# A change to a kernel

A Trainium2 kernel in raw Bass. Each change is traced through the code before it is run; then its result is given, and at the end why.

## The inputs

From the reference program:

~~~python
kernel_name = 'mk_sandwich_d2_jaxref_r8_6951f2'
~~~

The reference program's inputs, by name, type and shape:

~~~text
L0_attn_x: float32 [16, 512, 128]
L0_attn_A: float32 [128]
L0_attn_B: float32 [128, 128]
L0_attn_W: float32 [128, 128]
L0_attn_b: float32 [128]
L0_ffn_n1_w: float32 [128]
L0_ffn_n2_w: float32 [128]
L0_ffn_wq: float32 [128, 128]
L0_ffn_wk: float32 [128, 128]
L0_ffn_wv: float32 [128, 128]
L0_ffn_wo: float32 [128, 128]
L0_ffn_qn_w: float32 [8]
L0_ffn_kn_w: float32 [8]
L0_ffn_gate_w: float32 [4, 128]
L0_ffn_e0_up: float32 [256, 128]
L0_ffn_e0_down: float32 [128, 256]
L0_ffn_e1_w1: float32 [256, 128]
L0_ffn_e1_w2: float32 [256, 128]
L0_ffn_e1_down: float32 [128, 256]
L0_ffn_e2_l1: float32 [256, 128]
L0_ffn_e2_l2: float32 [256, 256]
L0_ffn_e2_l3: float32 [256, 256]
L0_ffn_e2_l4: float32 [128, 256]
L0_ffn_e3_down: float32 [128, 128]
L0_ffn_e3_up: float32 [256, 128]
L0_ffn_e3_out: float32 [128, 256]
L1_attn_Wa_w: float32 [32, 128]
L1_attn_Wa_b: float32 [32]
L1_attn_log_gamma: float32 []
L1_attn_WB_w: float32 [32, 128]
L1_attn_WB_b: float32 [32]
L1_attn_WC_w: float32 [128, 32]
L1_attn_WC_b: float32 [128]
L1_attn_D_skip: float32 [128]
L1_attn_ln_w: float32 [128]
L1_attn_ln_b: float32 [128]
L1_ffn_w_gate: int32 [384, 128]
L1_ffn_w_up: int32 [384, 128]
L1_ffn_w_down: int32 [128, 384]
~~~

## The kernel

This version passes the check below. Parts that the changes do not touch are left out, as marked.

~~~python
import math
from contextlib import ExitStack
import numpy as np
import concourse.bass as bass
from concourse import mybir
F32 = mybir.dt.float32
BF16 = mybir.dt.bfloat16
I32 = mybir.dt.int32
ALU = mybir.AluOpType
ACT = mybir.ActivationFunctionType
AX = mybir.AxisListType
P = 128
B, T, D = 16, 512, 128
NT = T // P
# ... lines 15 to 17 left out
HEADS, HD = 16, 8
PAIRS = HEADS // 2
# ... lines 20 to 22 left out
STATE = 32
FREQS = STATE // 2
SLOTS = 6
# ... lines 26 to 35 left out
def constant_table():
# ... lines 37 to 41 left out
    row = np.arange(P)
# ... lines 43 to 45 left out
    turn = 2 * np.pi * ((n * f) % STATE) / STATE
# ... lines 47 to 52 left out
    for half in range(2):
        for j in range(4):
            rows, cols = slice(STATE * j, STATE * (j + 1)), slice(FREQS * (4 * half + j), FREQS * (4 * half + j + 1))
# ... lines 56 to 64 left out
def pipeline(eng, depth, *stages, unroll=2):
    lead = -(-(depth + 1) // unroll) * unroll
    def peeled(step):
        for s, work in stages:
            if 0 <= step - s < B:
                work((step - s) // unroll, (step - s) % unroll)
    for step in range(lead):
        peeled(step)
    with eng.Fori(0, (B - lead) // unroll) as i:
        for n in range(unroll):
            for s, work in stages:
                p = (n - s) % unroll
                work(i + (lead + n - s - p) // unroll, p)
    for step in range(B, B + depth - 1):
        peeled(step)
def counted(n):
    return max(n, 0) if isinstance(n, int) else n
def in_twos(eng, first, second):
    first(0, 0)
    with eng.Fori(0, B // 2 - 1) as i:
# ... lines 85 to 88 left out
    last = B // 2 - 1
# ... lines 90 to 92 left out
def tiles(buf, b):
    return buf[:, bass.ds(b * NT, NT), :]
def per_tile(stat):
    return stat.unsqueeze(2).to_broadcast([P, NT, D])
def layer_stats(nc, dve, src, stats, moments):
    for t in range(NT):
        nc.vector.bn_stats(stats[:, t, :], src[:, t, :])
# ... lines 100 to 103 left out
def build(nc, io):
    with ExitStack() as whole:
        def sb(name, shape, dt=F32, ctx=whole):
            return ctx.enter_context(nc.sbuf_tensor(name, shape, dt))
# ... lines 108 to 110 left out
        ident = const[:, COLS["ident"][0]:COLS["ident"][1]]
        minus_half = sb("minus_half", [P, 16])
        bank = [whole.enter_context(nc.psum_tensor(f"bank{n}", [P, 512], F32)) for n in range(8)]
        stack = nc.dram_tensor("qk_parts", (B, 3, 2, P, T), BF16, kind="Internal").ap()
        values = nc.dram_tensor("v_ones", (B, P, NT * HEADS * (HD + 1)), F32, kind="Internal").ap()
        common = dict(scratch=(stack, values), nc=nc, io=io, X=X, XL=XL, const=const, ident=ident, minus_half=minus_half, bank=bank)
        for phase in PHASES:
            with ExitStack() as ctx:
                phase(ctx=ctx, sb=lambda name, shape, dt=F32, ctx=ctx: sb(name, shape, dt, ctx),
                      sem=lambda name, ctx=ctx: ctx.enter_context(nc.semaphore(name)), **common)
def const_part(const, name, rows=P):
    return const[0:rows, COLS[name][0]:COLS[name][1]]
def bcast_rows(ap, n=P):
    return ap.rearrange("(a n) -> a n", a=1).to_broadcast([n, ap.shape[0]])
def column(ap):
    return ap.rearrange("(n a) -> n a", a=1)
def first_layer(nc, io, X, XL, const, ident, minus_half, bank, ctx, sb, sem, scratch):
    BT, WT = sb("s1_BT", [P, P]), sb("s1_WT", [P, P])
    Acol, Arow = sb("s1_A", [P, 1]), sb("s1_Abc", [P, T])
# ... lines 130 to 134 left out
    xT, h = sb("s1_xT", [P, 2, T]), sb("s1_h", [P, 2, T])
    loaded, x_in = sem("s1_loaded"), [sem(f"s1_x{n}") for n in range(4)]
# ... lines 137 to 143 left out
    STAGES, PEELED = 5, 6
    with nc.Block() as block:
        @block.sync
        def _(sp):
            sp.dma_start(const[:, :], io["consts"][:, :]).then_inc(loaded, 16)
            for n in range(4):
                sp.dma_start(X[:, n * PIECE:(n + 1) * PIECE, :], x_dram[:, n * PIECE:(n + 1) * PIECE, :]).then_inc(x_in[n], 16)
                if n == 0:
                    sp.dma_start(BT[:, :], io["BT"][:, :]).then_inc(loaded, 16)
                    sp.dma_start(WT[:, :], io["WT"][:, :]).then_inc(loaded, 16)
                    sp.dma_start(Acol[:, :], column(io["A"])).then_inc(loaded, 16)
                    for t in range(NT):
                        sp.dma_start(bias[:, t * D:(t + 1) * D], io["b"].rearrange("(a f) -> a f", a=1)).then_inc(loaded, 16)
        @block.vector
        def _(dve):
            nc.vector.memset(ones[:, :], 1.0)
            nc.vector.memset(minus_half[:, :], -0.5).then_inc(filled, 1)
            dve.wait_ge(loaded, LOADS)
            nc.vector.tensor_copy(Arow[:, :], Acol[:, :].to_broadcast([P, T]))
            def x_stats(i, p):
                b = 2 * i + p
                if isinstance(b, int):
# ... lines 166 to 172 left out
            def normalise(i, p):
# ... lines 174 to 176 left out
                for t in range(NT):
                    last = nc.vector.tensor_scalar(xl[:, p, t, :], X[:, b * NT + t, :], moments[:, p, 0, t, 0:1],
                                                   rstd[:, p, 0, t:t + 1], ALU.subtract, ALU.mult)
# ... lines 180 to 192 left out
            def normalise_y(i, p):
# ... lines 194 to 196 left out
                for t in range(NT):
                    last = nc.vector.tensor_scalar(z[:, p, t, :], y_bank[p][:, t * P:(t + 1) * P], moments[:, p, 1, t, 0:1],
                                                   rstd[:, p, 1, t:t + 1], ALU.subtract, ALU.mult)
                last.then_inc(z_ready, 1)
                dve.drain()
            pipeline(dve, STAGES, (4, normalise_y), (0, x_stats), (1, normalise), (3, y_stats), (2, scan))
        @block.gpsimd
        def _(pool):
# ... lines 205 to 215 left out
            pipeline(pool, STAGES, (4, add), (0, invert_x), (3, invert_y))
        @block.scalar
        def _(act):
# ... lines 219 to 223 left out
            pipeline(act, STAGES, (1, copy_xT))
        @block.tensor
        def _(pe):
            pe.wait_ge(loaded, LOADS)
            pe.wait_ge(filled, 1)
            def turn(i, p):
# ... lines 230 to 232 left out
                for t in range(NT):
                    last = nc.tensor.transpose(xT_bank[p][:, t * P:(t + 1) * P], xl[:, p, t, :], ident)
                last.then_inc(turned, 1)
            def project(i, p):
# ... lines 237 to 247 left out
                                            start=False, stop=(t == NT - 1))
                last.then_inc(y_ready, 1)
            pipeline(pe, STAGES, (3, output), (2, project), (1, turn))
# ... lines 251 to 257 stand in the diff
    ve, rstd = sb("q_ve", [P, 2, 2, NT]), sb("q_rstd", [P, 2, 2, NT])
    h, hT = sb("q_h", [P, 2, NT, D]), sb("q_hT", [P, 2, T])
    sq, rroot, qn, rest = sb("q_sq", [P, 2, 2, T]), sb("q_rroot", [P, 2, 2, T]), sb("q_qn", [P, 2, 2, T]), sb("q_rest", [P, 2, 2, T])
    parts = sb("q_parts", [P, 2, 3, 2, T], BF16)
    v1 = sb("q_v1", [P, 2, NT, HEADS, HD + 1])
    loaded, filled = sem("q_loaded"), sem("q_filled")
# ... lines 264 to 270 left out
    stack, values = scratch
    with nc.Block() as block:
        @block.sync
        def _(sp):
            for dst, name in ((Wq, "WqT"), (Wk, "WkT"), (Wv, "WvT")):
                sp.dma_start(dst[:, :], io[name][:, :]).then_inc(loaded, 16)
            for n, name in enumerate(("n1_w", "qn_w", "kn_w")):
                sp.dma_start(cols[:, n:n + 1], column(io[name])).then_inc(loaded, 16)
            def store_v(i, p):
                b = 2 * i + p
                sp.wait_ge(v1_ready, b + 1)
                sp.dma_start(values[bass.ds(b, 1), :, :].rearrange("a p n -> (a p) n"),
                             v1[:, p, :, :, :].rearrange("p t h d -> p (t h d)")).then_inc(v_stored[p], 16)
            def store(i, p):
                b = 2 * i + p
# ... lines 286 to 292 stand in the diff
        def _(dve):
            nc.vector.memset(cols[:, 3:4], RMS_EPS)
            nc.vector.memset(v1[:, :, :, :, HD:HD + 1].rearrange("p a t h d -> p (a t h) d"), 1.0).then_inc(filled, 1)
            dve.wait_ge(loaded, 96)
            def x_stats(i, p):
# ... lines 298 to 302 left out
            def normalise(i, p):
# ... lines 304 to 306 left out
                for t in range(NT):
                    nc.vector.tensor_scalar(XL[:, b * NT + t, :], X[:, b * NT + t, :], moments[:, p, t, 0:1], rstd[:, p, 0, t:t + 1],
                                            ALU.subtract, ALU.mult)
                    last = nc.vector.tensor_scalar(h[:, p, t, :], X[:, b * NT + t, :], moments[:, p, t, 0:1], rstd[:, p, 1, t:t + 1],
                                                   ALU.subtract, ALU.mult)
                last.then_inc(h_ready, 1)
                dve.drain()
            def norm(i, p):
# ... lines 315 to 318 left out
                                               ALU.mult).then_inc(qn_ready, 1)
            def leave(i, p):
                b = 2 * i + p
# ... lines 322 to 328 stand in the diff
                pool.wait_ge(var1, 2 * i + p + 1)
                nc.gpsimd.tensor_tensor(rstd[:, p, :, :], ve[:, p, :, :], minus_half[:, 0:2 * NT].rearrange("p (a t) -> p a t", a=2),
                                        ALU.pow).then_inc(rstd1, 1)
            def low(i, p):
# ... lines 333 to 339 stand in the diff
            act.wait_ge(filled, 1)
            def copy_hT(i, p):
                b = 2 * i + p
# ... lines 343 to 345 left out
            def squares(i, p):
# ... lines 347 to 353 left out
                nc.scalar.activation(v1[:, p, :, :, 0:HD], v_bank[:, :].rearrange("p (t h d) -> p t h d", t=NT, h=HEADS),
                                     ACT.Copy).then_inc(v1_ready, 1)
            def roots(i, p):
# ... lines 357 to 363 left out
            def high(i, p):
                act.wait_ge(qn_ready, 2 * i + p + 1)
                act.wait_ge(stored[p], 16 * i)
                nc.scalar.activation(parts[:, p, 0, :, :], qn[:, p, :, :], ACT.Copy).then_inc(high_ready, 1)
# ... lines 368 to 374 stand in the diff
            def turn(i, p):
                b = 2 * i + p
                pe.wait_ge(h_ready, b + 1)
                pe.wait_ge(hT_ready, b)
                for t in range(NT):
                    last = nc.tensor.transpose(hT_bank[:, t * P:(t + 1) * P], h[:, p, t, :], ident)
                last.then_inc(turned, 1)
            def project(i, p):
# ... lines 383 to 391 left out
            def means(i, p):
                b = 2 * i + p
                pe.wait_ge(sq_ready, b + 1)
                pe.wait_ge(rroot_ready, b)
# ... lines 396 to 402 stand in the diff
GROUPS = HEADS // GROUP
SCORES = UNITS * GROUPS
LAST_OF_TILE = {max(k for k, u in enumerate(SCORE_UNITS) if u[0] == kt): kt for kt in range(NT)}
def order_of_work():
    for g in range(GROUPS):
        for k in range(UNITS):
# ... lines 409 to 414 left out
            if g and k == 8:
                yield "turn", g - 1, 0
# ... lines 417 to 420 left out
            if g == 2 and k == 6:
                yield "shift", 0, 0
    yield "values", 3, 2
    yield "values", 3, 3
    yield "turn", 3, 0
    yield "project", 0, 0
    yield "shift", 1, 0
def attention_layer(nc, io, X, XL, const, ident, minus_half, bank, ctx, sb, sem, scratch):
    stack, values = scratch
    Q, K = sb("a_Q", [P, 2, PAIRS, T], BF16), sb("a_K", [P, 2, 2, PAIRS, T], BF16)
    V = sb("a_V", [P, 2, NT, HEADS, HD + 1])
    Wo = sb("a_Wo", [P, WIDE])
    identb, maskb = sb("a_identb", [P, P], BF16), sb("a_maskb", [P, P], BF16)
# ... lines 434 to 444 stand in the diff
    max_ready, max_taken, nparts_ready, shift_turned = sem("a_max_ready"), sem("a_max_taken"), sem("a_nparts"), sem("a_shift_turned")
    shift_copied, shift_in = sem("a_shift_copied"), [sem("a_shift_in0"), sem("a_shift_in1")]
    pv_done, outT_ready, turned, ao_ready = sem("a_pv_done"), sem("a_outT_ready"), sem("a_turned"), sem("a_ao_ready")
    ao_turned, aoT_ready, wo_ready, wo_taken = sem("a_ao_turned"), sem("a_aoT_ready"), sem("a_wo_ready"), sem("a_wo_taken")
    pool_tick = sem("a_pool_tick")
    score_bank, max_bank, pv_bank, turn_bank, misc_bank = bank[0:3], bank[3:5], bank[5], bank[6], bank[7]
    SCALE = float(HD) ** -0.5
    n_pv = GROUPS * NT
    def stack_count(b, p):
        return ((b + p) // 2 + 1) * 192 if isinstance(b, int) else (b - p) * 96 + 192 * (p + 1)
    def v_count(b, p):
        return (b // 2 + 1) * 16 if isinstance(b, int) else (b - p) * 8 + 16
    def run(eng, step):
        for g in range(GROUPS):
            for k in range(UNITS):
                step("max", g, k, -1, 1)
            if g == 1:
                step("shift", 0, 0, -1, 1)
        step("shift", 1, 0, -1, 1)
        with eng.Fori(0, B // 2 - 1) as i:
            for p in range(2):
                for kind, g, k in order_of_work():
                    step(kind, g, k, 2 * i + p, p)
        for b in (B - 2, B - 1):
# ... lines 469 to 515 stand in the diff
                    for x, j in enumerate(heads):
                        h = GROUP * g + j
                        last = nc.tensor.matmul(score_bank[n % 3][:, x * wide:(x + 1) * wide], K[0:SHIFTED, p, h % 2, h // 2, kt * P:(kt + 1) * P],
                                                Q[0:SHIFTED, p, h // 2, kt * P:T], start=True, stop=True)
                    last.then_inc(score_ready, 1)
                if kind == "max":
                    n = g * UNITS + k
                    qt, heads = MAX_UNITS[k]
                    if k == 0 and g % 2 == 0:
                        pe.wait_ge(stacked[mp][g // 2], stack_count(b, p))
                    pe.wait_ge(max_taken, m * SCORES + max(n - 1, 0))
                    wide = P * (qt + 1)
                    for x, j in enumerate(heads):
                        h = GROUP * g + j
                        at = x * wide
                        nc.tensor.matmul(max_bank[n % 2][:, at:at + wide], Q[0:ROWS, mp, h // 2, qt * P:(qt + 1) * P],
                                         K[0:ROWS, mp, h % 2, h // 2, 0:wide], start=True, stop=False)
                        last = nc.tensor.matmul(max_bank[n % 2][:, at + wide - P:at + wide], identb[:, :], maskb[:, :],
                                                start=False, stop=True)
                    last.then_inc(max_ready, 1)
                if kind == "values":
# ... lines 537 to 542 left out
                    for j in range(GROUP):
                        last = nc.tensor.matmul(pv_bank[32 * j:32 * j + HD + 1, kt * P:T], V[:, p, kt, GROUP * g + j, :], E[kt][:, j, :],
                                                start=(kt == 0), stop=(kt == NT - 1))
                    last.then_inc(pv_done, 1)
                if kind == "turn":
# ... lines 548 to 552 left out
                    for t in range(NT):
                        last = nc.tensor.transpose(turn_bank[:, t * P:(t + 1) * P], outT[:, t * P:(t + 1) * P], ident)
                    last.then_inc(turned, 1)
                if kind == "project":
                    pe.wait_ge(ao_ready, (b + 1) * GROUPS)
                    for t in range(NT):
                        last = nc.tensor.transpose(turn_bank[:, t * P:(t + 1) * P], ao[:, t, :], ident)
                    last.then_inc(ao_turned, 1)
                    pe.wait_ge(aoT_ready, b + 1)
                    pe.wait_ge(shift_copied, 2 * m if isinstance(b, int) and m == B else 2 * m + 1)
# ... lines 563 to 566 left out
                if kind == "shift":
                    pe.wait_ge(nparts_ready, 2 * m + g + 1)
                    if g == 0:
                        pe.wait_ge(shift_copied, 2 * m)
                    elif isinstance(b, int) and b < 0:
                        pe.wait_ge(shift_copied, 1)
                    else:
                        pe.wait_ge(wo_taken, b + 1)
                    for t in range(NT):
                        last = nc.tensor.transpose(misc_bank[0:24, t * P:(t + 1) * P], nparts[:, t, :, :, :].rearrange("p a r c -> p (a r c)"), ident)
                    last.then_inc(shift_turned, 1)
# ... lines 578 to 584 stand in the diff
                    n = g * UNITS + k
                    kt, heads = SCORE_UNITS[k]
                    act.wait_ge(score_ready, b * SCORES + n + 1)
                    if g:
                        act.wait_ge(pv_done, b * n_pv + (g - 1) * NT + kt + 1)
                    wide = T - P * kt
                    nc.scalar.activation(E[kt][:, heads[0]:heads[-1] + 1, :],
                                         score_bank[n % 3][:, 0:len(heads) * wide].rearrange("p (h q) -> p h q", q=wide),
                                         ACT.Exp, scale=SCALE).then_inc(exp_done, 1)
                if kind == "values" and k == NT - 1:
                    act.wait_ge(pv_done, b * n_pv + g * NT + NT)
                    act.wait_ge(turned, b * GROUPS + g)
                    nc.scalar.activation(outT[:, :], pv_bank[:, :], ACT.Copy).then_inc(outT_ready, 1)
                if kind == "project":
                    act.wait_ge(ao_turned, b + 1)
# ... lines 600 to 629 stand in the diff
                if kind == "max":
                    n = g * UNITS + k
                    qt, heads = MAX_UNITS[k]
                    dve.wait_ge(max_ready, m * SCORES + n + 1)
                    if k == 0:
                        dve.wait_ge(nparts_ready, 2 * m)
                    wide, h0, nh = P * (qt + 1), GROUP * g + heads[0], len(heads)
                    src = max_bank[n % 2][:, 0:nh * wide].rearrange("p (h q) -> p h q", q=wide)
# ... lines 638 to 641 left out
                    else:
                        dst = neg[:, qt, :, h0 // 2:h0 // 2 + 2].rearrange("p r a -> p a r")
                        src = src.rearrange("p (a r) q -> p a r q", r=2)
                    nc.vector.tensor_reduce(out=dst, in_=src, axis=AX.X, op=ALU.max, negate=True).then_inc(max_taken, 1)
                if kind == "turn":
                    dve.wait_ge(turned, b * GROUPS + g + 1)
                    o = turn_bank[:, :].rearrange("p (n c) -> p n c", c=32)
                    nc.vector.reciprocal(inv[:, :], o[:, :, HD])
                    dve.drain()
                    nc.vector.tensor_tensor(ao[:, :, 32 * g:32 * g + 32].rearrange("p t (j d) -> p t j d", d=HD),
                                            o[:, :, 0:HD].rearrange("p (t j) d -> p t j d", t=NT),
                                            inv[:, :].rearrange("p (t j) -> p t j", t=NT).unsqueeze(3).to_broadcast([P, NT, GROUP, HD]),
                                            ALU.mult).then_inc(ao_ready, 1)
                    dve.drain()
                if kind == "project":
                    dve.wait_ge(wo_ready, b + 1)
                    dst = XL[:, bass.ds(b * NT, NT), MASKED:D]
                    nc.vector.tensor_tensor(dst, misc_bank[:, 0:NT * WIDE].rearrange("p (t f) -> p t f", t=NT), dst, ALU.add).then_inc(wo_taken, 1)
# ... lines 660 to 666 stand in the diff
                    kt = LAST_OF_TILE[k]
                    pool.wait_ge(exp_done, b * SCORES + g * UNITS + k + 1)
                    pool.sem_inc(pool_tick, 1)
                    nc.gpsimd.affine_select(out=E[kt][:, :, 0:P], in_=E[kt][:, :, 0:P], compare_op=ALU.is_ge, fill=0.0, base=0,
                                            pattern=[[0, GROUP], [1, P]], channel_multiplier=-1).then_inc(kept, 1)
                if kind == "max" and g % 2 == 1 and k == UNITS - 1:
                    hf = g // 2
                    pool.wait_ge(max_taken, m * SCORES + (g + 1) * UNITS)
                    pool.wait_ge(shift_turned, 2 * m + hf)
                    pool.sem_inc(pool_tick, 1)
# ... lines 677 to 689 stand in the diff
HC2 = 2
MOE_ORDER = [("up", "e0u", "x", 1, 2), ("up", "e1a", "x", 1, 2), ("up", "e1b", "x", 1, 2), ("up", "e2a", "x", 1, 2),
             ("out", 0), ("up", "e3a", "x", 1, 1), ("up", "e2b", "G1", 2, 2), ("out", 1), ("up", "e3b", "G3", 1, 2),
# ... lines 693 to 695 left out
MOE_TO = {"e0u": "H0", "e1a": "S1", "e1b": "H1", "e2a": "G1", "e3a": "G3", "e2b": "G2", "e3b": "H3", "e2c": "G4"}
MOE_LAST = {0: "H0", 1: "H1", 2: "G4", 3: "H3"}
def expert_layer(nc, io, X, XL, const, ident, minus_half, bank, ctx, sb, sem, scratch):
    STAGES = 6
# ... lines 700 to 708 left out
    xfT = sb("e_xfT", [P, 2, T])
    hid = {name: sb(f"e_{name}", [P, 1 if name == "G3" else HC2, T]) for name in ("H0", "S1", "H1", "G1", "G2", "G3", "G4", "H3")}
    euler = sb("e_euler", [P, NT * EXPERTS])
    lg, part, pr, tv = (sb(f"e_{x}", [P, NT, EXPERTS]) for x in ("lg", "part", "pr", "tv"))
    top, cmp1, cmp2 = sb("e_top", [P, NT]), sb("e_cmp1", [P, NT, EXPERTS, EXPERTS]), sb("e_cmp2", [P, NT, EXPERTS, EXPERTS])
    wts = sb("e_wts", [P, NT, EXPERTS])
    loaded, filled = sem("e_loaded"), sem("e_filled")
# ... lines 716 to 724 left out
    def up_free(eng, n, b):
# ... lines 726 to 728 left out
        if name == "e1b":
            eng.wait_ge(mul_done, b + 1)
        else:
            eng.wait_ge(act_done, b * n_act + act_at[name] + 1)
    def made(eng, name, b):
        if name == "H1":
            eng.wait_ge(mul_done, b + 1)
        elif name != "x":
            src = [k for k, v in MOE_TO.items() if v == name][0]
            eng.wait_ge(act_done, b * n_act + act_at[src] + 1)
    with nc.Block() as block:
        @block.sync
        def _(sp):
            for name, w in W.items():
                sp.dma_start(w[:, :, :], io[name + "T"].rearrange("(c p) f -> p c f", p=P)).then_inc(loaded, 16)
            for e in range(EXPERTS):
                n = 1 if io[f"d{e}T"].shape[0] == P else 2
                sp.dma_start(down[:, e, 0:n, :], io[f"d{e}T"].rearrange("(c p) f -> p c f", p=P)).then_inc(loaded, 16)
            sp.dma_start(gate[:, :], io["gateT"][:, :]).then_inc(loaded, 16)
            sp.dma_start(n2w[:, :], column(io["n2_w"])).then_inc(loaded, 16)
        @block.tensor
        def _(pe):
            pe.wait_ge(loaded, LOADS)
            def turn(i, p):
# ... lines 753 to 755 left out
                for t in range(NT):
                    last = nc.tensor.transpose(xT_bank[:, t * P:(t + 1) * P], xf[:, p, t, :], ident)
# ... lines 758 to 766 left out
            def experts(i, p, steps):
                b = 2 * i + p
                for step in steps:
                    if step[0] == "up":
                        _, name, src, n_in, n_chunks = step
                        n = up_at[name]
                        up_free(pe, n, b)
                        made(pe, src, b)
                        for c in range(n_chunks):
                            for k in range(n_in):
                                rhs = xfT[:, p, :] if src == "x" else hid[src][:, k, :]
# ... lines 778 to 792 left out
            pipeline(pe, STAGES, (3, lambda i, p: experts(i, p, MOE_ORDER[:half])), (2, score),
                     (3, lambda i, p: experts(i, p, MOE_ORDER[half:])), (1, turn))
        @block.scalar
        def _(act):
            act.wait_ge(loaded, LOADS)
# ... lines 798 to 815 left out
            pipeline(act, STAGES, (3, functions), (1, copy_xfT))
        @block.gpsimd
        def _(pool):
# ... lines 819 to 823 left out
            def exponentials(i, p):
                pool.wait_ge(diff_ready, 2 * i + p + 1)
                nc.gpsimd.tensor_tensor(pr[:, :, :].rearrange("p t e -> p (t e)"), euler[:, :],
                                        part[:, :, :].rearrange("p t e -> p (t e)"), ALU.pow).then_inc(exp_ready, 1)
# ... lines 828 to 834 left out
            pipeline(pool, STAGES, (5, add), (0, invert_x), (2, exponentials), (4, invert_y))
        @block.vector
        def _(dve):
# ... lines 838 to 852 left out
            def differences(i, p):
# ... lines 854 to 857 left out
                nc.vector.tensor_scalar(part[:, :, :], raw, 0.0, -FMAX, ALU.min, ALU.max).then_inc(logits_taken, 1)
                dve.drain()
                nc.vector.tensor_tensor(lg[:, :, :], lg[:, :, :], part[:, :, :], ALU.add)
# ... lines 861 to 863 left out
                nc.vector.tensor_tensor(part[:, :, :], lg[:, :, :], top[:, :].unsqueeze(2).to_broadcast([P, NT, EXPERTS]),
                                        ALU.subtract).then_inc(diff_ready, 1)
                dve.drain()
            def weights(i, p):
# ... lines 868 to 872 left out
                nc.vector.tensor_tensor(pr[:, :, :], pr[:, :, :], top[:, :].unsqueeze(2).to_broadcast([P, NT, EXPERTS]), ALU.mult)
                dve.drain()
                full = [P, NT, EXPERTS, EXPERTS]
                mine, other = pr[:, :, :].unsqueeze(3).to_broadcast(full), pr[:, :, :].unsqueeze(2).to_broadcast(full)
# ... lines 877 to 879 left out
                nc.vector.tensor_tensor(cmp1[:, :, :, :], cmp1[:, :, :, :], earlier.unsqueeze(1).to_broadcast(full), ALU.mult)
# ... lines 881 to 893 left out
                nc.vector.tensor_tensor(wts[:, :, :], tv[:, :, :], top[:, :].unsqueeze(2).to_broadcast([P, NT, EXPERTS]), ALU.mult)
# ... lines 895 to 915 left out
            def normalise_y(i, p):
# ... lines 917 to 919 left out
                for t in range(NT):
                    last = nc.vector.tensor_scalar(z[:, p, t, :], XL[:, b * NT + t, :], moments2[:, p, t, 0:1], rstd[:, p, 1, t:t + 1],
                                                   ALU.subtract, ALU.mult)
                last.then_inc(z_ready, 1)
                dve.drain()
            pipeline(dve, STAGES, (3, weights), (3, multiply), (3, lambda i, p: combine(i, p, 0)), (5, normalise_y), (0, f_stats),
# ... lines 926 to 928 left out
CHUNKS = T // CHUNK
SETS = 2
def spectral_layer(nc, io, X, XL, const, ident, minus_half, bank, ctx, sb, sem, scratch):
# ... lines 932 to 936 left out
    xn, xnT = sb("s3_xn", [P, 2, NT, D]), sb("s3_xnT", [P, 2, T])
    a_in, u_in = sb("s3_a", [P, 4, T]), sb("s3_u", [P, 4, T])
    A = sb("s3_A", [P, 2, SETS, T])
    HP = sb("s3_HP", [P, 4, SETS * CHUNKS, CHUNK])
    squares, mag = sb("s3_squares", [P, 2, SETS, T]), sb("s3_mag", [P, SETS, T])
    An, Un, Hn, gn = (sb(f"s3_{x}", [8, SETS, T]) for x in ("An", "Un", "Hn", "gn"))
    two = sb("s3_two", [P, 1])
    by, ends = sb("s3_by", [P, 3, 4, SETS * CHUNKS]), sb("s3_ends", [P, 2, 4, SETS * CHUNKS])
    loaded, gamma_ready = sem("s3_loaded"), sem("s3_gamma")
# ... lines 946 to 949 left out
    with nc.Block() as block:
        @block.sync
        def _(sp):
            sp.dma_start(WaT[:, :], io["WaT"][:, :]).then_inc(loaded, 16)
            sp.dma_start(WBT[:, :], io["WBT"][:, :]).then_inc(loaded, 16)
            sp.dma_start(WCT[:, :], io["WCT4"][:, :]).then_inc(loaded, 16)
            for n, name in enumerate(("ln_w", "ln_b", "Wa_b4", "WB_b4")):
                sp.dma_start(cols[:, n:n + 1], column(io[name])).then_inc(loaded, 16)
            sp.dma_start(cols[:, 4:5], io["log_gamma"].rearrange("(a n) -> a n", a=1).to_broadcast([P, 1])).then_inc(loaded, 16)
            sp.dma_start(skip_w[:, :], bcast_rows(io["D_skip"])).then_inc(loaded, 16)
            for t in range(NT):
                sp.dma_start(out_b[:, t * D:(t + 1) * D], bcast_rows(io["WC_b"])).then_inc(loaded, 16)
        @block.vector
        def _(dve):
            dve.wait_ge(gamma_ready, 1)
            def x_stats(i, p):
# ... lines 966 to 971 left out
            def normalise(i, p):
# ... lines 973 to 975 left out
                for t in range(NT):
                    nc.vector.tensor_scalar(XL[:, b * NT + t, :], X[:, b * NT + t, :], moments[:, q, t, 0:1], rstd[:, q, 0, t:t + 1],
                                            ALU.subtract, ALU.mult)
                    last = nc.vector.tensor_scalar(xn[:, q, t, :], X[:, b * NT + t, :], moments[:, q, t, 0:1], rstd[:, q, 1, t:t + 1],
                                                   ALU.subtract, ALU.mult)
                last.then_inc(xn_ready, 1)
                dve.drain()
            def times_gamma(i, p):
# ... lines 984 to 990 stand in the diff
                q = p % 2
# ... lines 992 to 998 stand in the diff
            nc.scalar.activation(cols[:, 5:6], cols[:, 4:5], ACT.Sigmoid).then_inc(gamma_ready, 1)
            def copy_xnT(i, p):
                b = 4 * i + p
                act.wait_ge(turned, b + 1)
                act.wait_ge(au_ready, counted(b - 1))
                nc.scalar.activation(xnT[:, p % 2, :], xnT_bank[:, :], ACT.Identity, scale=cols[:, 0:1], bias=cols[:, 1:2]).then_inc(xnT_ready, 1)
            def take(i, p):
                if p == 3:
# ... lines 1007 to 1013 stand in the diff
            def turn(i, p):
                b = 4 * i + p
                pe.wait_ge(xn_ready, b + 1)
                pe.wait_ge(xnT_ready, b)
                for t in range(NT):
                    last = nc.tensor.transpose(xnT_bank[:, t * P:(t + 1) * P], xn[:, p % 2, t, :], ident)
                last.then_inc(turned, 1)
            def project(i, p):
                pe.wait_ge(xnT_ready, 4 * i + p + 1)
                pe.wait_ge(au_taken, i)
# ... lines 1024 to 1030 stand in the diff
    ny = const_part(const, "dft_ny")
    hp_h = HP[:, :, :, :].rearrange("p (c k) m s -> p c k (m s)", c=2)
    with nc.Block() as block:
        @block.tensor
        def _(pe):
            for n, (src, mat) in enumerate(((a_in, re), (a_in, im), (u_in, re), (u_in, im))):
                for s in range(SETS):
                    for half in range(2):
                        last = nc.tensor.matmul(bank[2 * n + s][:, :], mat[:, half * P:(half + 1) * P], src[:, 2 * s + half, :],
                                                start=(half == 0), stop=(half == 1))
                    last.then_inc(spec_ready, 1)
            for n, src in enumerate((a_in, u_in)):
                for s in range(SETS):
                    pe.wait_ge(spec_taken, 2 * n + s + 1)
                    for half in range(2):
                        last = nc.tensor.matmul(bank[2 * n + s][0:8, :], ny[:, half * 8:half * 8 + 8], src[:, 2 * s + half, :],
# ... lines 1047 to 1049 left out
        def _(act):
            for n in range(4):
                for s in range(SETS):
                    act.wait_ge(spec_ready, 2 * n + s + 1)
                    dst = A[:, n % 2, s, :] if n < 2 else hp_h[:, n % 2, 0, s * T:(s + 1) * T]
                    nc.scalar.activation(dst, bank[2 * n + s][:, :], ACT.Copy).then_inc(spec_taken, 1)
                if n == 1:
                    act.drain()
                    nc.scalar.activation(squares[:, :, :, :], A[:, :, :, :], ACT.Square).then_inc(squared, 1)
# ... lines 1059 to 1065 left out
            nc.scalar.activation(mag[:, :, :], squares[:, 0, :, :], ACT.Sqrt).then_inc(mag_ready, 1)
# ... lines 1067 to 1070 left out
        def _(dve):
# ... lines 1072 to 1075 left out
            nc.vector.tensor_tensor(squares[:, 0, :, :], squares[:, 0, :, :], squares[:, 1, :, :], ALU.add).then_inc(mag2_ready, 1)
# ... lines 1077 to 1090 left out
            def times(dst, left_re, left_im, right):
# ... lines 1092 to 1094 left out
                nc.vector.tensor_tensor(dst[2][:, 0:2], dst[0][:, 0:2], dst[1][:, 2:4], ALU.subtract)
# ... lines 1096 to 1100 left out
            for s in range(1, CHUNK):
                times((by_re, by_im, step), Am[:, 0, :, s].unsqueeze(1).to_broadcast([P, 4, M]),
                      Am[:, 1, :, s].unsqueeze(1).to_broadcast([P, 4, M]), HP[:, :, :, s - 1])
# ... lines 1104 to 1108 left out
            while d < CHUNKS:
# ... lines 1110 to 1112 left out
                for s in range(SETS):
                    w = [x[:, :, s, :] for x in v]
                    times(w, cur[:, 1, s, d:].unsqueeze(1).to_broadcast([P, 4, n]),
                          cur[:, 3, s, d:].unsqueeze(1).to_broadcast([P, 4, n]), cur[:, :, s, 0:n])
# ... lines 1117 to 1122 left out
            flat = squares[:, :, :, :].rearrange("p c s (k t) -> p c s k t", t=CHUNK)
# ... lines 1124 to 1126 left out
            for c in range(2):
                for half, (x, y) in enumerate(((1, 2 * c), (3, 2 - 2 * c))):
                    nc.vector.tensor_tensor(flat[:, half, :, 1:, :], hp5[:, x, :, 1:, :],
                                            carry[:, y, :, 0:n].unsqueeze(3).to_broadcast([P, SETS, n, CHUNK]), ALU.mult)
                dve.drain()
                nc.vector.tensor_tensor(flat[:, 0, :, 1:, :], flat[:, 0, :, 1:, :], flat[:, 1, :, 1:, :],
                                        ALU.subtract if c == 0 else ALU.add)
# ... lines 1134 to 1136 left out
    hT = sb("s3_hT", [P, 2, T])
# ... lines 1138 to 1143 left out
    with nc.Block() as block:
        @block.tensor
        def _(pe):
            def states(i, p):
                half = p // 4
                if p % 4 == 0:
                    lhs = slice(half * P, (half + 1) * P)
                    pe.wait_ge(h_taken, counted(2 * i + half - 1))
                    nc.tensor.matmul(h_bank[half][:, :], ire[:, lhs], hp_h[:, 0, 0, bass.ds(i * T, T)], start=True, stop=False)
                    nc.tensor.matmul(h_bank[half][:, :], iim[:, lhs], hp_h[:, 1, 0, bass.ds(i * T, T)], start=False, stop=False)
                    nc.tensor.matmul(h_bank[half][:, :], iny[:, lhs], Hn[:, i, :], start=False, stop=True).then_inc(h_ready, 1)
            def output(i, p):
# ... lines 1156 to 1158 left out
                rows = slice(STATE * j, STATE * (j + 1))
                row = slice(STATE * j, STATE * j + 1)
                nc.tensor.matmul(y_bank[p % 2][:, :], ones[row, :], out_b[row, :], start=True, stop=False)
                for t in range(NT):
                    last = nc.tensor.matmul(y_bank[p % 2][:, t * P:(t + 1) * P], hT[rows, half, t * P:(t + 1) * P], WCT[rows, :],
                                            start=False, stop=(t == NT - 1))
                last.then_inc(y_ready, 1)
            pipeline(pe, 4, (1, output), (0, states), unroll=8)
        @block.scalar
        def _(act):
            def take(i, p):
# ... lines 1170 to 1174 left out
            pipeline(act, 4, (0, take), unroll=8)
        @block.gpsimd
        def _(pool):
            def skips(i, p):
                b = 8 * i + p
                pool.wait_ge(y_taken, counted(b - 1))
                nc.gpsimd.tensor_tensor(skip[:, p % 2, :, :], tiles(XL, b), skip_w[:, :].unsqueeze(1).to_broadcast([P, NT, D]),
                                        ALU.mult).then_inc(skip_ready, 1)
            def invert(i, p):
# ... lines 1184 to 1189 left out
            pipeline(pool, 4, (0, skips), (2, invert), (3, add), unroll=8)
        @block.vector
        def _(dve):
# ... lines 1193 to 1202 left out
            def normalise_y(i, p):
# ... lines 1204 to 1206 left out
                for t in range(NT):
                    last = nc.vector.tensor_scalar(z[:, q, t, :], y[:, q, t, :], moments2[:, q, t, 0:1], rstd[:, q, 1, t:t + 1],
                                                   ALU.subtract, ALU.mult)
# ... lines 1210 to 1212 left out
def swiglu_layer(nc, io, X, XL, const, ident, minus_half, bank, ctx, sb, sem, scratch):
    HC = HIDDEN // P
    STAGES = 6
# ... lines 1216 to 1223 left out
    loaded, scaled = sem("s4_loaded"), sem("s4_scaled")
# ... lines 1225 to 1231 left out
    with nc.Block() as block:
        @block.sync
        def _(sp):
            sp.dma_start(raw[:, 0, :], io["w_gateT"][:, :]).then_inc(loaded, 16)
            sp.dma_start(raw[:, 1, :], io["w_upT"][:, :]).then_inc(loaded, 16)
            sp.dma_start(raw[:, 2, :].rearrange("p (c f) -> p c f", c=HC),
                         io["w_downT"].rearrange("(c p) f -> p c f", p=P)).then_inc(loaded, 16)
            with sp.Fori(0, B) as b:
                sp.wait_ge(added, b + 1)
                sp.dma_start(out_dram[:, bass.ds(b * NT, NT), :], tiles(X, b)).then_inc(stored, 16)
            sp.wait_ge(stored, 16 * B)
        @block.vector
        def _(dve):
            dve.wait_ge(loaded, 48)
# ... lines 1246 to 1250 left out
            def x_stats(i, p):
# ... lines 1252 to 1255 left out
            def normalise(i, p):
# ... lines 1257 to 1320 left out
        def _(pe):
            pe.wait_ge(scaled, 1)
            def turn(i, p):
# ... lines 1324 to 1354 left out
def load_only(nc, io, X, XL, const, ident, minus_half, bank, ctx, sb, sem, scratch):
# ... lines 1356 to 1365 left out
def store_only(nc, io, X, XL, const, ident, minus_half, bank, ctx, sb, sem, scratch):
# ... lines 1367 to 1410 left out
~~~

## The check

Each version is built for the chip and then run in the instruction-level simulator with its race detector on. The run must end, and the outputs must be finite and agree with the reference within bounds. A version can fail by a data race, a semaphore race, a deadlock, NaN or inf, wrong values, a read of memory that it has not written, or a refusal by the build. The simulator fills memory that was never written with NaN and refuses most reads of bytes that still belong to an earlier tile. The race detector takes semaphore waits and drains, with what follows from them, as order. Queue order serves between TensorE's matmuls and transposes, except in the row-tile case below; on another engine it does not order a compute instruction's write after an earlier compute instruction's read, whatever the distance. It also counts as data races, when nothing orders them, two engines on one PSUM bank and 32-partition quadrant, reads included; two matmuls from different row tiles of one tiling mode into one bank and quadrant; and two Pool instructions in which different Q7 cores both read or both write the same 16 partitions, the cores being counted from each operand's start partition. A wait on an engine's compute instruction covers its earlier compute instructions. Most reads of SBUF or PSUM bytes last written under another tensor's name are refused, padding included.

## Change 1, to the kernel above

~~~diff
--- before.py
+++ after.py
@@ -251,7 +251,7 @@
 ROWS = SLOTS * HD * 2
 SHIFTED = ROWS + 6
 def qkv_layer(nc, io, X, XL, const, ident, minus_half, bank, ctx, sb, sem, scratch):
-    STAGES = 6
+    STAGES = 7
     Wq, Wk, Wv = sb("q_Wq", [P, D]), sb("q_Wk", [P, D]), sb("q_Wv", [P, D])
     cols = sb("q_cols", [P, 4])
     stats, moments = sb("q_stats", [P, NT, 6]), sb("q_moments", [P, 2, NT, 2])
@@ -286,7 +286,7 @@
                 sp.wait_ge(low_ready, b + 1)
                 sp.dma_start(stack[bass.ds(b, 1), :, :, :, :].rearrange("a c k r n -> (a r) c k n"),
                              parts[:, p, :, :, :]).then_inc(stored[p], 16)
-            pipeline(sp, STAGES, (5, store), (3, store_v))
+            pipeline(sp, STAGES, (6, store), (4, store_v))
             for s in stored + v_stored:
                 sp.wait_ge(s, B // 2 * 16)
         @block.vector
@@ -322,7 +322,7 @@
                 dve.wait_ge(high_ready, b + 1)
                 dve.wait_ge(low_ready, counted(b - 1))
                 nc.vector.tensor_tensor(rest[:, p, :, :], qn[:, p, :, :], parts[:, p, 0, :, :], ALU.subtract).then_inc(rest_ready, 1)
-            pipeline(dve, STAGES, (1, normalise), (4, leave), (0, x_stats), (3, norm))
+            pipeline(dve, STAGES, (2, normalise), (4, norm), (0, x_stats), (5, leave))
         @block.gpsimd
         def _(pool):
             def invert(i, p):
@@ -333,7 +333,7 @@
                 b = 2 * i + p
                 pool.wait_ge(mid_ready, b + 1)
                 nc.gpsimd.tensor_tensor(parts[:, p, 2, :, :], rest[:, p, :, :], parts[:, p, 1, :, :], ALU.subtract).then_inc(low_ready, 1)
-            pipeline(pool, STAGES, (0, invert), (5, low))
+            pipeline(pool, STAGES, (6, low), (0, invert))
         @block.scalar
         def _(act):
             act.wait_ge(loaded, 96)
@@ -368,7 +368,7 @@
             def mid(i, p):
                 act.wait_ge(rest_ready, 2 * i + p + 1)
                 nc.scalar.activation(parts[:, p, 1, :, :], rest[:, p, :, :], ACT.Copy).then_inc(mid_ready, 1)
-            pipeline(act, STAGES, (5, mid), (4, high), (3, roots), (2, squares), (1, copy_hT))
+            pipeline(act, STAGES, (6, mid), (4, roots), (3, squares), (5, high), (2, copy_hT))
         @block.tensor
         def _(pe):
             pe.wait_ge(loaded, 96)
@@ -396,7 +396,7 @@
                 for n in range(2):
                     last = nc.tensor.matmul(mean_bank[n][:, :], headmean, sq[:, p, n, :], start=True, stop=True)
                 last.then_inc(mean_ready, 1)
-            pipeline(pe, STAGES, (3, means), (2, project), (1, turn))
+            pipeline(pe, STAGES, (4, means), (3, project), (2, turn))
 SCORE_UNITS = [(0, (h,)) for h in range(4)] + [(1, (h,)) for h in range(4)] + [(2, (0, 1)), (2, (2, 3)), (3, (0, 1, 2, 3))]
 MAX_UNITS = [(0, (0, 1, 2, 3)), (1, (0, 1)), (1, (2, 3))] + [(2, (h,)) for h in range(4)] + [(3, (h,)) for h in range(4)]
 UNITS = len(SCORE_UNITS)
@@ -434,11 +434,11 @@
     E = [sb(f"a_E{kt}", [P, GROUP, T - P * kt]) for kt in range(NT)]
     neg = sb("a_neg", [P, NT, 2, PAIRS])
     nb, nr = sb("a_nb", [P, 2, NT, 2, 4], BF16), sb("a_nr", [P, NT, 2, 4])
-    nparts = sb("a_nparts", [P, NT, 3, 2, 4])
+    nparts = sb("a_nparts", [P, NT, 2, 3, 4])
     shiftT = sb("a_shiftT", [24, T], BF16)
     outT, inv = sb("a_outT", [P, T]), sb("a_inv", [P, NT * GROUP])
     ao, aoT = sb("a_ao", [P, NT, D]), sb("a_aoT", [P, T])
-    loaded, prepared = sem("a_loaded"), sem("a_prepared")
+    loaded, prepared, zeroed, pool_zeroed = sem("a_loaded"), sem("a_prepared"), sem("a_zeroed"), sem("a_pool_zeroed")
     stacked = [[sem(f"a_stacked{p}{hf}") for hf in range(2)] for p in range(2)]
     v_in = [sem("a_v_in0"), sem("a_v_in1")]
     score_ready, exp_done, kept = sem("a_score_ready"), sem("a_exp_done"), sem("a_kept")
@@ -469,47 +469,71 @@
             for kind, g, k in order_of_work():
                 if b < B - 1 or kind not in ("max", "shift"):
                     step(kind, g, k, b, b % 2)
+    def shift_rows(ops, eng, p):
+        eng.drain()
+        ops.memset(K[ROWS:ROWS + 3, p, 0, :, :], 1.0)
+        ops.memset(K[ROWS:SHIFTED, p, 1, :, :], 1.0)
+        eng.drain()
+        return ops.memset(K[ROWS:ROWS + 3, p, 1, :, :], 0.0)
     with nc.Block() as block:
         @block.sync
         def _(sp):
             sp.dma_start(Wo[:, :], io["WoT"][:, :]).then_inc(loaded, 16)
-            sp.wait_ge(prepared, 3)
-            def load(b, p):
-                for hf in range(2):
-                    pairs = slice(4 * hf, 4 * hf + 4)
-                    if not (isinstance(b, int) and b < 2):
-                        sp.wait_ge(score_ready, (b - 2) * SCORES + (hf + 1) * SCORES // 2)
-                    for par in range(2):
-                        src = stack[bass.ds(b, 1), :, :, par * 64:par * 64 + 64, :].rearrange("a c k (d r) n -> (a c) k d r n", r=PAIRS)
-                        slot = 0
-                        for c in range(3):
-                            rows = slice((par * SLOTS + slot) * HD, (par * SLOTS + slot + 3 - c) * HD)
-                            sp.dma_start(Q[rows, p, pairs, :],
-                                         src[c:c + 1, 0, :, pairs, :].to_broadcast([3 - c, HD, 4, T])).then_inc(stacked[p][hf], 16)
-                            sp.dma_start(K[rows, p, par, pairs, :],
-                                         src[0:3 - c, 1, :, pairs, :]).then_inc(stacked[p][hf], 16)
-                            slot += 3 - c
+            def load(b, p, hf):
+                pairs = slice(4 * hf, 4 * hf + 4)
+                if not (isinstance(b, int) and b < 2):
+                    sp.wait_ge(score_ready, (b - 2) * SCORES + (hf + 1) * SCORES // 2)
+                for par in range(2):
+                    src = stack[bass.ds(b, 1), :, :, par * 64:par * 64 + 64, :].rearrange("a c k (d r) n -> (a c) k d r n", r=PAIRS)
+                    slot = 0
+                    for c in range(3):
+                        rows = slice((par * SLOTS + slot) * HD, (par * SLOTS + slot + 3 - c) * HD)
+                        sp.dma_start(Q[rows, p, pairs, :],
+                                     src[c:c + 1, 0, :, pairs, :].to_broadcast([3 - c, HD, 4, T])).then_inc(stacked[p][hf], 16)
+                        sp.dma_start(K[rows, p, par, pairs, :],
+                                     src[0:3 - c, 1, :, pairs, :]).then_inc(stacked[p][hf], 16)
+                        slot += 3 - c
+            def load_v(b, p):
                 if not (isinstance(b, int) and b < 2):
                     sp.wait_ge(pv_done, (b - 1) * n_pv)
                 sp.dma_start(V[:, p, :, :, :].rearrange("p t h d -> p (t h d)"),
                              values[bass.ds(b, 1), :, :].rearrange("a p n -> (a p) n")).then_inc(v_in[p], 16)
-            load(0, 0)
-            load(1, 1)
+            def shift(m, p, hf):
+                sp.wait_ge(shift_copied, 2 * m + hf + 1)
+                sp.dma_start(Q[ROWS:SHIFTED, p, 4 * hf:4 * hf + 4, :], shiftT[:, :]).then_inc(shift_in[hf], 16)
+            sp.wait_ge(zeroed, 1)
+            load(0, 0, 0)
+            load(0, 0, 1)
+            load_v(0, 0)
+            sp.wait_ge(pool_zeroed, 1)
+            load(1, 1, 0)
+            shift(0, 0, 0)
+            load(1, 1, 1)
+            load_v(1, 1)
+            shift(0, 0, 1)
             with sp.Fori(0, B // 2 - 1) as i:
                 for p in range(2):
-                    load(2 * i + p + 2, p)
+                    load(2 * i + p + 2, p, 0)
+                    shift(2 * i + p + 1, 1 - p, 0)
+                    shift(2 * i + p + 1, 1 - p, 1)
+                    load(2 * i + p + 2, p, 1)
+                    load_v(2 * i + p + 2, p)
+            shift(B - 1, 1, 0)
+            shift(B - 1, 1, 1)
         @block.tensor
         def _(pe):
             pe.wait_ge(loaded, 16)
-            pe.wait_ge(prepared, 5)
+            pe.wait_ge(prepared, 1)
             def step(kind, g, k, b, p):
                 m, mp = b + 1, 1 - p
                 im = (m - mp) // 2 if isinstance(m, int) else None
                 if kind == "score":
                     n = g * UNITS + k
                     kt, heads = SCORE_UNITS[k]
+                    if isinstance(b, int) and b == 0 and n == 0:
+                        pe.wait_ge(prepared, 4)
                     if k == 0 and g % 2 == 0:
-                        pe.wait_ge(shift_in[g // 2], (b + 1) * 96)
+                        pe.wait_ge(shift_in[g // 2], 16 * (b + 1))
                     if n >= 3:
                         pe.wait_ge(exp_done, b * SCORES + n - 2)
                     wide = T - P * kt
@@ -578,7 +602,6 @@
             run(pe, step)
         @block.scalar
         def _(act):
-            act.wait_ge(prepared, 5)
             def step(kind, g, k, b, p):
                 m, mp = b + 1, 1 - p
                 if kind == "score":
@@ -600,30 +623,16 @@
                     nc.scalar.activation(aoT[:, :], turn_bank[:, :], ACT.Copy).then_inc(aoT_ready, 1)
                 if kind == "shift":
                     act.wait_ge(shift_turned, 2 * m + g + 1)
-                    act.wait_ge(shift_in[1 - g], m * 96 if g == 0 else (m + 1) * 96)
+                    act.wait_ge(shift_in[1 - g], 16 * m if g == 0 else 16 * (m + 1))
                     nc.scalar.activation(shiftT[:, :], misc_bank[0:24, :], ACT.Copy).then_inc(shift_copied, 1)
-                    act.wait_ge(shift_copied, 2 * m + g + 1)
-                    for part in range(3):
-                        for par in range(2):
-                            row = ROWS + 3 * par + part
-                            act.dma_start(Q[row:row + 1, mp, 4 * g:4 * g + 4, :],
-                                          shiftT[part * 8 + par * 4:part * 8 + par * 4 + 4, :]).then_inc(shift_in[g], 16)
             run(act, step)
         @block.vector
         def _(dve):
-            nc.vector.memset(K[:, :, :, :, :].bitcast(F32), 0.0)
-            nc.vector.memset(pv_bank[:, :], 0.0).then_inc(prepared, 1)
-            dve.drain()
-            for par in range(2):
-                heads = K[:, :, par, :, :]
-                if par == 0:
-                    nc.vector.memset(heads[ROWS:ROWS + 3], 1.0).then_inc(prepared, 1)
-                else:
-                    nc.vector.memset(heads[ROWS:ROWS + 6], 1.0)
-                    dve.drain()
-                    nc.vector.memset(heads[ROWS:ROWS + 3], 0.0).then_inc(prepared, 1)
-            nc.vector.tensor_copy(identb[:, :], ident).then_inc(prepared, 1)
+            nc.vector.memset(K[:, 0, :, :, :].bitcast(F32), 0.0).then_inc(zeroed, 1)
+            nc.vector.memset(pv_bank[:, :], 0.0)
+            nc.vector.tensor_copy(identb[:, :], ident)
             nc.vector.tensor_copy(maskb[:, :], const_part(const, "mask")).then_inc(prepared, 1)
+            shift_rows(nc.vector, dve, 0).then_inc(prepared, 1)
             dve.drain()
             def step(kind, g, k, b, p):
                 m = b + 1
@@ -660,7 +669,8 @@
             run(dve, step)
         @block.gpsimd
         def _(pool):
-            pool.wait_ge(prepared, 5)
+            nc.gpsimd.memset(K[:, 1, :, :, :].bitcast(F32), 0.0).then_inc(pool_zeroed, 1)
+            shift_rows(nc.gpsimd, pool, 1).then_inc(prepared, 1)
             def step(kind, g, k, b, p):
                 m = b + 1
                 if kind == "score" and k in LAST_OF_TILE:
@@ -677,13 +687,13 @@
                     src = neg[:, :, :, 4 * hf:4 * hf + 4]
                     nc.gpsimd.tensor_copy(nb[:, 0, :, :, :], src)
                     pool.drain()
-                    nc.gpsimd.tensor_copy(nparts[:, :, 0, :, :], nb[:, 0, :, :, :])
+                    nc.gpsimd.tensor_copy(nparts[:, :, :, 0, :], nb[:, 0, :, :, :])
                     nc.gpsimd.tensor_tensor(nr[:, :, :, :], src, nb[:, 0, :, :, :], ALU.subtract)
                     pool.drain()
                     nc.gpsimd.tensor_copy(nb[:, 1, :, :, :], nr[:, :, :, :])
                     pool.drain()
-                    nc.gpsimd.tensor_copy(nparts[:, :, 1, :, :], nb[:, 1, :, :, :])
-                    nc.gpsimd.tensor_tensor(nparts[:, :, 2, :, :], nr[:, :, :, :], nb[:, 1, :, :, :], ALU.subtract).then_inc(nparts_ready, 1)
+                    nc.gpsimd.tensor_copy(nparts[:, :, :, 1, :], nb[:, 1, :, :, :])
+                    nc.gpsimd.tensor_tensor(nparts[:, :, :, 2, :], nr[:, :, :, :], nb[:, 1, :, :, :], ALU.subtract).then_inc(nparts_ready, 1)
                     pool.drain()
             run(pool, step)
 EXPERTS = 4
@@ -984,7 +994,7 @@
                 if p == 3:
                     dve.wait_ge(au_taken, i + 1)
                     nc.vector.tensor_scalar(a_in[:, i, :], a_in[:, i, :], cols[:, 5:6], None, ALU.mult)
-            pipeline(dve, 4, (1, normalise), (0, x_stats), (3, times_gamma), unroll=4)
+            pipeline(dve, 5, (2, normalise), (0, x_stats), (4, times_gamma), unroll=4)
         @block.gpsimd
         def _(pool):
             def invert(i, p):
@@ -992,7 +1002,7 @@
                 pool.wait_ge(var1, 4 * i + p + 1)
                 nc.gpsimd.tensor_tensor(rstd[:, q, :, :], ve[:, q, :, :], minus_half[:, 0:2 * NT].rearrange("p (a t) -> p a t", a=2),
                                         ALU.pow).then_inc(rstd1, 1)
-            pipeline(pool, 4, (0, invert), unroll=4)
+            pipeline(pool, 5, (0, invert), unroll=4)
         @block.scalar
         def _(act):
             act.wait_ge(loaded, LOADS)
@@ -1007,7 +1017,7 @@
                     act.wait_ge(au_ready, 4 * i + 4)
                     nc.scalar.activation(u_in[:, i, :], u_bank[:, :], ACT.Identity, bias=cols[:, 3:4])
                     nc.scalar.activation(a_in[:, i, :], a_bank[:, :], ACT.Tanh, bias=cols[:, 2:3]).then_inc(au_taken, 1)
-            pipeline(act, 4, (2, take), (1, copy_xnT), unroll=4)
+            pipeline(act, 5, (3, take), (2, copy_xnT), unroll=4)
         @block.tensor
         def _(pe):
             pe.wait_ge(loaded, LOADS)
@@ -1024,7 +1034,7 @@
                 rows = slice(STATE * p, STATE * (p + 1))
                 nc.tensor.matmul(a_bank[rows, :], WaT[:, :], xnT[:, p % 2, :], start=True, stop=True)
                 nc.tensor.matmul(u_bank[rows, :], WBT[:, :], xnT[:, p % 2, :], start=True, stop=True).then_inc(au_ready, 1)
-            pipeline(pe, 4, (2, project), (1, turn), unroll=4)
+            pipeline(pe, 5, (3, project), (2, turn), unroll=4)
     spec_ready, spec_taken, squared, mag2_ready = sem("s3_spec_ready"), sem("s3_spec_taken"), sem("s3_squared"), sem("s3_mag2")
     mag_ready, clamped, gate_ready = sem("s3_mag_ready"), sem("s3_clamped"), sem("s3_gate")
     re, im = const_part(const, "dft_re"), const_part(const, "dft_im")
~~~

### Trace

1. The diff, in order.
 - qkv: `STAGES` 6 to 7. Every stage except `x_stats` and `invert` moves one step later, and the order inside DVE, Pool and ACT steps changes. Buffers: `moments`, `ve`, `rstd`, `h`, `qn`, `rest`, `parts`.
 - attention: `nparts` becomes [P, NT, 2, 3, 4]; semaphores `zeroed` and `pool_zeroed` are new.
 - `shift_rows` is new and writes K rows 96 to 101.
 - sync: `load` is split by half, `load_v` is separate, and `shift` moves here from ACT as one DMA per half. `shift_in` now counts 16 per batch.
 - tensor: initial wait `prepared` 5 to 1; new wait `prepared` 4 before the first score.
 - ACT: the `prepared` wait and the shift DMAs are gone.
 - DVE: the preparation is rewritten. Pool: its wait is replaced by a memset and `shift_rows`.
 - spectral: depth 4 to 5, with later stages moved by one.

2. Pipeline trips, qkv. `lead` = 8 for depth 7, the Fori makes 4 trips, and the tail runs steps 16 to 21. Stage 6 handles batch 0 at step 6 and batch 15 at step 21. For n=0, s=6: p=0, index i+1, batch 2 at step 8. All 16 batches are covered.

3. qkv, distance 2 with two slots. Does `x_stats(2)` overwrite `moments[:,0]` before `normalise(0)` has read it? At step 2 DVE issues `normalise(0)`, which ends in `dve.drain()`, and only then `x_stats(2)`. Pool's `invert(2)` waits `var1` 3, which follows that drain, so `rstd` is safe too. At steps 0 and 1 two `x_stats` now stand next to each other. The drains inside `layer_stats` are left out, but the first layer's printed order already gives it the same adjacency with `(0, x_stats)` before `(1, normalise)`.

4. qkv tail. Does `norm(14)` at step 18 write `qn[:,0]` while `leave(12)` still reads it, with no `normalise` left to drain? ACT at step 18 runs `mid(12)` first, which waits `rest_ready` 13, and only then `roots(14)`. The body of `norm` is partly left out, but it uses the root. Its dependence on `roots(14)` carries the order. In the steady state `normalise` drains between them.

5. qkv, circular waits at step s. `mid(s-6)` needs `leave(s-6)` of step s-1. `roots(s-4)` needs `means(s-4)`, which needs `squares(s-4)` of step s-1. `high(s-5)` needs `norm(s-5)` and `store(s-7)`, both of step s-1. `leave(s-5)` needs `high(s-5)` and `low(s-7)`. `low(s-6)` needs `mid(s-6)`, and `invert(s)` needs `x_stats(s)`. No arrow returns to its own start.

6. Spectral. `lead` = 8, Fori 2 trips, tail 16 to 19; stage 4 reaches batch 15 at step 19. `project(4i)` at step 4i+3 waits `au_taken` i, raised by `take` at step 4i+2. `normalise` precedes `x_stats` and drains, as in step 3. This closes.

7. Shift layout. The transpose turns `nparts` columns into row 12·par + 4·part + pair of `shiftT`. The DMA target `Q[ROWS:SHIFTED, p, 4 * hf:4 * hf + 4, :]` walks 6 rows by 4 pairs by 512, giving Q row 96+3·par+part. K row 96..98 is 1 for parity 0, and 99..101 is 1 for parity 1 after the final memset. Both sides hold 24·512 elements, and the existing loads already pair [24,4,T] with [3,8,4,T]. The values agree.

8. Shift counts. Batch 0: ACT raises `shift_copied` to 1, sync's `shift(0,0,0)` brings `shift_in[0]` to 16, and score waits 16·(0+1). The second ACT copy waits `shift_in[0]` 16 before overwriting `shiftT`. The next batch waits `shift_in[1]` 16·m. Batch 15 ends with `shift(B - 1, 1, 1)`. These fit.

9. K preparation. Slot 0 is zeroed by DVE (`zeroed`) and slot 1 by Pool (`pool_zeroed`); sync waits for each before loading that slot. Loads touch rows 0 to 95 and `shift_rows` rows 96 to 101, and start partition 96 is quadrant aligned. `shift_rows` drains before each overlapping write. No race on K is found.

10. Counting `prepared`. In the old code the increments were `pv_bank`, parity 0, parity 1, `identb` and `maskb`, five in all, matching the wait of 5. In the new code `maskb` gives 1 on DVE, `shift_rows(nc.vector, dve, 0).then_inc(prepared, 1)` gives 1, and `shift_rows(nc.gpsimd, pool, 1).then_inc(prepared, 1)` gives 1. `shift_rows` holds no other increment, K's memsets raise `zeroed` and `pool_zeroed`, and the `pv_bank` and `identb` lines now raise nothing. The total is 3.

11. Does anything else raise it before the first score? Sync raises `loaded`, `stacked`, `v_in` and `shift_in`; ACT's printed lines never raise `prepared`. The left-out lines sit inside step bodies which the old exact count of five did not need. PE executes `pe.wait_ge(prepared, 4)` at b = 0, n = 0, and the semaphore stands at 3 for ever. PE never issues the score, so `score_ready` stays 0 and ACT's wait for 1 never ends. Pool waits for `exp_done`, and sync's `load(2, 0, 0)` waits `score_ready` SCORES/2 = 22. The kernel stops.

12. The earlier wait `pe.wait_ge(prepared, 1)`: is it tied to `maskb`? DVE and Pool raise the same semaphore with no order between them, so Pool's increment could satisfy it before `identb`, `maskb` and the `pv_bank` memset are finished. DVE issues one large memset and three short instructions before its increment, whereas Pool issues one large memset and three further large ones, so DVE would normally come first. This is a possible semaphore race.

13. Weighing. The pipelines and the new shift layout hold. Two faults remain: the ambiguous threshold of 1, which depends on how increments from two engines are judged, and the threshold of 4 against three increments, which no schedule can meet. The latter is certain, so a hang at the first score is the forecast, with the semaphore race as the main alternative.

Verdict before the run: it deadlocks (chance of passing: 3 in 100).

### Result

The version failed with a semaphore race.

~~~text
SemaphoreRace: PE (I-2315) waits for semaphore $141 a_prepared >= 1, which can be met by DVE (I-5203) (incremented it to 1) and also by Pool (I-5906) (incremented it to 2): on hardware the wait may pass after either.
~~~

## Trying a fix

Step 12 found this: the PE wait for `a_prepared` >= 1 (I-2315) is met by DVE (I-5203), the `maskb` copy or the DVE `shift_rows`, or by Pool (I-5906), its `shift_rows`. The count must belong to DVE alone, so Pool raises `pool_zeroed` instead. The hang of step 11 does not occur: `run` reaches score 0 inside `Fori`, where `b` is no int, so `pe.wait_ge(prepared, 4)` is never emitted.

~~~diff
--- before.py
+++ after.py
@@ -531,6 +531,4 @@
                     n = g * UNITS + k
                     kt, heads = SCORE_UNITS[k]
-                    if isinstance(b, int) and b == 0 and n == 0:
-                        pe.wait_ge(prepared, 4)
                     if k == 0 and g % 2 == 0:
                         pe.wait_ge(shift_in[g // 2], 16 * (b + 1))
@@ -594,4 +592,6 @@
                         pe.wait_ge(shift_copied, 2 * m)
                     elif isinstance(b, int) and b < 0:
+                        pe.wait_ge(prepared, 2)
+                        pe.wait_ge(pool_zeroed, 2)
                         pe.wait_ge(shift_copied, 1)
                     else:
@@ -671,5 +671,6 @@
         def _(pool):
             nc.gpsimd.memset(K[:, 1, :, :, :].bitcast(F32), 0.0).then_inc(pool_zeroed, 1)
-            shift_rows(nc.gpsimd, pool, 1).then_inc(prepared, 1)
+            shift_rows(nc.gpsimd, pool, 1).then_inc(pool_zeroed, 1)
+            pool.drain()
             def step(kind, g, k, b, p):
                 m = b + 1
~~~

DVE now raises `prepared` twice and Pool raises `pool_zeroed` twice, with a drain between the two each time, so the waits for 1 are unambiguous. The waits for 2 sit in the last shift before the loop, ahead of every score, and meet exact totals. The added Pool drain keeps core 0's memset of partitions 96 to 98 apart from core 6's first copy. No cycle arises, since preparation waits for nothing. A fault in the reordered pipelines remains the main risk. Chance of passing: 83 in 100.

The patched version passed the check.

The run confirms that the patched version passes in the simulator; it was not run on a chip. It cures the race, because one engine now raises `prepared`. The two new waits for 2 add no order that `max_taken` and `nparts_ready` had not already given, and the early "max" start is kept. The added `pool.drain()` was not tested alone; it answers a separate hazard, which the message does not name. The cause left open which DVE line is I-5203: "incremented it to 1" fits only the `maskb` copy.

## Why change 1 failed

The rule that decides the case: a wait for at least a count races with an increment that it did not count but that can meet it in place of a counted one, unless that increment is ordered after the wait or after the increments that were counted. Pool's was ordered after neither. DVE's own `shift_rows` increment is harmless, since a drain orders it after the `maskb` copy. In the passing kernel all five increments came from DVE, and PE waited for the full total.

The wait of 4 is a dead line, not a second fault. The only step with `b` equal to 0 comes from the `Fori`, as `2 * i + p`, and the integers passed to score steps are `B - 2` and `B - 1`. K's extra rows are still safe in the failing version: before the loop PE waits for `max_taken` and `nparts_ready`, which DVE and Pool raise after their `shift_rows`.

A chip is exposed to the race too: the Trainium skill's architecture page says that engines run in parallel and synchronise only through semaphores. If Pool came first, PE could read `identb` or `maskb` before they are written. This was not run on a chip.

The trace in hindsight. Step 12 reached the reported fault but called it "possible" by weighing instruction lengths: "so DVE would normally come first". The checker judges order by waits and drains, not durations. Pool's path to its increment is only memsets and drains, with no wait on DVE or PE, so the ambiguity is there on every schedule.

Step 9 looks only for races on K's bytes and misses a hazard between Q7 cores. In Pool's last memset of `shift_rows` core 0 writes partitions 96 to 98, and in the first `tensor_copy` into `nb` core 6 writes them too. In change 1 no printed drain or wait orders the two; the added `pool.drain()` does.

Step 10 counts three increments correctly. Step 11 is wrong: "PE executes `pe.wait_ge(prepared, 4)` at b = 0, n = 0" overlooks `isinstance(b, int)`. Batch 0 is scored in the first trip of the `Fori`, where `b` is an expression, so the line builds no wait. The hang that step 13 called "certain" therefore does not exist, and the verdict rested on it. This rests on the printed code: the reported race is at PE's first wait on `prepared`, ahead of every score, so the message does not bear on a later hang. The patched version removes the dead line and puts waits into the last shift before the loop, where `b` is the integer -1.

To carry over. When a preparation done by one engine is divided between two, check every wait on the shared semaphore: a threshold below the total that either engine's unordered increment can meet is a race whatever the timing. Before counting a guarded wait as a hang, check with which values, integers or loop expressions, its guard is called.
